# A change to a kernel

A Trainium2 kernel in raw Bass. Each change is traced through the code before it is run; then its result is given, and at the end why.

## The inputs

From the reference program:

~~~python
kernel_name = 'mk_adaln_d1_jaxref_r8_0d29f3'
_drawn_inputs = setup_inputs
def setup_inputs(seed: int=0):
    np.random.seed(seed)
    _w = jnp.asarray
    def _L0_attn_setup():
        import jax, jax.numpy as jnp
        import numpy as np
        EPS = 1.1920929e-07
        def _rms(x):
            return x * jax.lax.rsqrt(jnp.mean(x * x, axis=-1, keepdims=True) + EPS)
        key = jax.random.key(seed)
        k0, k1, k2, k3 = jax.random.split(key, 4)
        B, S, D, DFF = (4, 256, 256, 1024)
        x = jax.random.normal(k0, (B, S, D), dtype=jnp.float32)
        w_qkv = jax.random.normal(k1, (3 * D, D), dtype=jnp.float32) * 0.02
        w_swiglu = jax.random.normal(k2, (2 * DFF, D), dtype=jnp.float32) * 0.02
        w_out = jax.random.normal(k3, (D, DFF), dtype=jnp.float32) * 0.02
        return {'x': x, 'w_qkv': w_qkv, 'w_swiglu': w_swiglu, 'w_out': w_out}
    _L0_attn_in = _L0_attn_setup()
    def _L0_ffn_setup():
        import jax, jax.numpy as jnp
        import numpy as np
        DIM_IN = 256
        DIM_HIDDEN = 1024
        key = jax.random.key(seed)
        k_x, k_g, k_u, k_d = jax.random.split(key, 4)
        s_in = 1.0 / np.sqrt(DIM_IN)
        s_hid = 1.0 / np.sqrt(DIM_HIDDEN)
        x = jax.random.normal(k_x, (4, 256, DIM_IN), dtype=jnp.float32)
        w_gate = jax.random.uniform(k_g, (DIM_HIDDEN, DIM_IN), jnp.float32, -s_in, s_in)
        w_up = jax.random.uniform(k_u, (DIM_HIDDEN, DIM_IN), jnp.float32, -s_in, s_in)
        w_down = jax.random.uniform(k_d, (DIM_IN, DIM_HIDDEN), jnp.float32, -s_hid, s_hid)
        return {'x': x, 'w_gate': w_gate, 'w_up': w_up, 'w_down': w_down}
    _L0_ffn_in = _L0_ffn_setup()
    _L0_c = _w((lambda *s: np.random.randn(*s).astype(np.float32) * 0.05)(1, 256))
    _L0_wmod = _w((lambda *s: np.random.randn(*s).astype(np.float32) * 0.05)(256, 6 * 256) * 256 ** (-0.5))
    _d = {'L0_attn_x': _L0_attn_in['x'], 'L0_attn_w_qkv': _L0_attn_in['w_qkv'], 'L0_attn_w_swiglu': _L0_attn_in['w_swiglu'], 'L0_attn_w_out': _L0_attn_in['w_out'], 'L0_ffn_w_gate': _L0_ffn_in['w_gate'], 'L0_ffn_w_up': _L0_ffn_in['w_up'], 'L0_ffn_w_down': _L0_ffn_in['w_down'], 'L0_c': _L0_c, 'L0_wmod': _L0_wmod}
    _x0 = _d['L0_attn_x']
    _d['L0_attn_x'] = jax.random.normal(jax.random.fold_in(jax.random.key(seed), 1), (1, 2048, 256), dtype=_x0.dtype)
    del _x0
    return _d
def setup_inputs(seed=0):
    import zlib
    import numpy as np
    out = dict(_drawn_inputs(seed))
    spreads = {}
    factors = {'L0_attn_w_qkv': 8.0,
     'L0_attn_w_swiglu': 8.0,
     'L0_attn_w_out': 8.0,
     'L0_ffn_w_gate': 8.0,
     'L0_ffn_w_up': 8.0,
     'L0_ffn_w_down': 8.0}
    for name, (base, spread) in spreads.items():
        noise = np.random.default_rng([zlib.crc32(name.encode()), seed]).standard_normal(out[name].shape)
        drawn = base * np.exp(spread * noise) if base else spread * noise
        out[name] = jnp.asarray(drawn.astype(out[name].dtype))
    for name, factor in factors.items():
        out[name] = (out[name] * factor).astype(out[name].dtype)
    return out
~~~

## The kernel

This version passes the check below. Parts that the changes do not touch are left out, as marked.

~~~python
import concourse.bass as bass
from concourse import mybir
from contextlib import ExitStack
P = 128
S, D, F = 2048, 256, 1024
CH = 512
NC = S // CH
TT = CH // P
KD = D // P
J = F // P
LN_EPS = 1e-05
RMS_EPS = 1.1920929e-07
CUM_EPS = 1e-06
GATE_MIN = 0.25
MIX, FFN = 0, 1
# ... lines 16 to 24 left out
SCAN_IN = {0: 1, 2: 2, 4: 3}
# ... lines 26 to 38 left out
def turn(what, which):
    return TRANSIT.index((what, which))
def adaln_kernel(nc, x_d, c_d, wmod_d, wqkv_d, wmix_up_d, wmix_out_d, wffn_up_d, wffn_down_d, out_d):
# ... lines 42 to 44 left out
    with ctx:
        at = [(nc.sbuf_base + 63) // 64 * 64]
        names = {}
        def place(name, shape, dt, offset=None):
            size = 4
            for n in shape[1:]:
                size *= n
            if offset is None:
                offset = at[0]
                at[0] += (size + 31) // 32 * 32
                assert at[0] <= nc.sbuf_usable_end, (name, at[0])
            names[name] = offset
            return nc.alloc_sbuf_tensor_at(name, shape, dt, offset=offset)
# ... lines 58 to 61 left out
        wqkv_hi, wqkv_lo, wqkv_raw = split_pair("wqkv", [P, 3, KD, D])
        up_hi, up_lo, up_raw, down_hi, down_lo, down_raw = ([None, None] for _ in range(6))
# ... lines 64 to 66 left out
        tok = place("tok", [P, NC, TT, D], f32)
        h_tok = place("h_tok", [P, TT, D], f32)
        hs_tok = place("hs_tok", [P, TT, D], f32)
# ... lines 70 to 75 left out
        q_fm, k_fm, v_fm = (place(n, [P, KD, CH], f32) for n in ("q_fm", "k_fm", "v_fm"))
        sq_q = place("sq_q", [P, KD, CH], f32, offset=names["hs_tok"])
        sq_k = place("sq_k", [P, KD, CH], f32, offset=names["h_tok"])
        sq_k0 = place("sq_k0", [P, KD, CH], f32, offset=names["x2_tok"])
        ss_hi, ss_lo = (place(n, [P, 2, CH], f32r) for n in ("ss_hi", "ss_lo"))
# ... lines 81 to 83 left out
        wmod = place("wmod", [P, KD, 6 * D], f32, offset=names["hid_hi"])
        assert names["hid_lo"] == names["hid_hi"] + HS_SLOTS * CH * 4 and KD * 6 * D == 2 * HS_SLOTS * CH
        mod_scale, mod_shift, gate_tok = (place(n, [P, D], f32) for n in ("mod_scale", "mod_shift", "gate_tok"))
        ident = place("ident", [P, P], f32)
        ones_r = place("ones_r", [P, P], f32r)
        ones = place("ones", [P, P], f32, offset=names["x2_hi"])
        silu_c = place("silu_c", [P, KD], f32)
        silu_c_wide = place("silu_c_wide", [P, KD, P], f32, offset=names["x2_lo"])
# ... lines 92 to 95 left out
        stats = place("stats", [P, TT, 6], f32)
        mean_var = place("mean_var", [P, TT, 2], f32)
        rstd = place("rstd", [P, TT], f32)
        stats2 = place("stats2", [P, TT, 6], f32)
        mean_var2 = place("mean_var2", [P, TT, 2], f32)
        rstd2 = place("rstd2", [P, TT], f32)
        h_sum = place("h_sum", [P, TT], f32)
        h_rms = place("h_rms", [P, TT], f32)
# ... lines 104 to 109 stand in the diff
        gate_ps = [pb(f"gate_ps{n}") for n in range(2)]
        up_ps = [pb(f"up_ps{n}") for n in range(2)]
        out_ps = [pb(f"out_ps{n}") for n in range(KD)]
        tr_ps = [pb(f"tr_ps{n}") for n in range(2)]
        r_q = sq_q[:, 0, :]
        def k_squares(c):
            return sq_k0 if c == 0 else sq_k
# ... lines 117 to 123 stand in the diff
        silu_c_ok, wide_ok = sem("silu_c_ok"), sem("wide_ok")
        mod_ps_ok, mod_ok, col_sb_ok, cols_ok = (sem(n) for n in ("mod_ps_ok", "mod_ok", "col_sb_ok", "cols_ok"))
        sum_full, sum_free = sem("sum_full"), sem("sum_free")
        dve_step, pool_step, act_step = sem("dve_step"), sem("pool_step"), sem("act_step")
        wqkv_hi_ok, wqkv_lo_ok = sem("wqkv_hi_ok"), sem("wqkv_lo_ok")
        w_hi_ok = [sem(f"w_hi_ok{layer}") for layer in (MIX, FFN)]
# ... lines 130 to 141 stand in the diff
            sem(n) for n in ("gate_full", "up_full", "silu_ok", "hid_ok", "hid_hi_ok", "hid_lo_ok", "down_done"))
# ... lines 143 to 154 stand in the diff
                link(engine.tensor_scalar(ss_hi[:, n, :], sq[:, 0, :], 1.0, 0.0, ALU.mult, ALU.add))
                engine.tensor_tensor(ss_lo[:, n, :], sq[:, 0, :], ss_hi[:, n, :].bitcast(f32), ALU.subtract).then_inc(ss_ok, 1)
        def split_lo(engine, wait_ge, layer, j):
            wait_ge(w_hi_ok[layer], 2 * j + 2)
            for hi, lo, raw in ((up_hi, up_lo, up_raw), (down_hi, down_lo, down_raw)):
                engine.tensor_tensor(lo[layer][:, j], raw[layer][:, j], hi[layer][:, j].bitcast(f32), ALU.subtract).then_inc(w_lo_ok[layer][j], 1)
        def y_low(engine, wait_ge, c):
            if c >= 1:
                wait_ge(up_full, J * (BLOCKS.index((MIX, c - 1)) + 1))
            for f in range(KD):
                wait_ge(y_hi_ok, KD * c + f + 1)
                engine.tensor_tensor(y_lo[:, f, :], v_fm[:, f, :], y_hi[:, f, :].bitcast(f32), ALU.subtract).then_inc(y_lo_ok, 1)
        block = ctx.enter_context(nc.Block())
        @block.sync
# ... lines 169 to 183 stand in the diff
            for c in range(2, NC):
                sp.dma_start(tok[:, c], tok_v[:, c]).then_inc(tok_in[c], 16)
            out_v = out_d.rearrange("a (c t p) d -> p (a c) t d", p=P, t=TT)
            for c in range(NC):
                for f in range(2):
                    sp.wait_ge(tr_free[f], turn("back", BLOCKS.index((FFN, c))) + 1)
                    sp.dma_start(out_v[:, c, 2 * f:2 * f + 2], tok[:, c, 2 * f:2 * f + 2]).then_inc(stored, 16)
# ... lines 191 to 209 stand in the diff
                            col = m * D + f * P
                            last = nc.tensor.matmul(up_ps[0][:, m * KD + f:m * KD + f + 1], wmod[:, k, col:col + P],
                                                    silu_c[:, k:k + 1], start=k == 0, stop=k == KD - 1)
                last.then_inc(mod_ps_ok, 1)
            def transit_transpose(what, which, src):
                n = turn(what, which)
                for f in range(KD):
                    if n >= 1:
                        pe.wait_ge(tr_free[f], n)
                    for t in range(TT):
# ... lines 220 to 226 stand in the diff
                transit_transpose("x", c, x2_tok)
            def transit_back(b):
                n = turn("back", b)
                pe.wait_ge(out_taken, KD * (b + 1))
                for g in range(2):
                    pe.wait_ge(tr_free[g], n)
                    for u in range(2):
                        for f in range(KD):
                            col = (u * KD + f) * P
# ... lines 236 to 242 stand in the diff
                    for f in range(KD):
# ... lines 244 to 250 stand in the diff
                        nc.tensor.matmul(tr_ps[f][:, :], wqkv_hi[:, part, k, cols_f], h_hi[:, k, :], start=k == 0, stop=False)
# ... lines 252 to 265 stand in the diff
            def hidden_tile(t):
                b, j = divmod(t, J)
                layer, c = BLOCKS[b]
                src_hi, src_lo = (y_hi, y_lo) if layer == MIX else (x2_hi, x2_lo)
                if j == 0:
                    pe.wait_ge(y_lo_ok if layer == MIX else x2_lo_ok, KD * (c + 1))
# ... lines 272 to 274 left out
                for which, bank, taken, full in ((1, gate_ps[t % 2], silu_ok, gate_full), (0, up_ps[t % 2], hid_ok, up_full)):
                    if t >= 2:
                        pe.wait_ge(taken, t - 1)
                    for k in range(KD):
                        nc.tensor.matmul(bank[:, :], hi[:, j, k, which, :], src_hi[:, k, :], start=k == 0, stop=False)
                        nc.tensor.matmul(bank[:, :], hi[:, j, k, which, :], src_lo[:, k, :], start=False, stop=False)
                        last = nc.tensor.matmul(bank[:, :], lo[:, j, k, which, :], src_hi[:, k, :], start=False, stop=k == KD - 1)
                    last.then_inc(full, 1)
            def down_tile(t):
# ... lines 284 to 292 left out
                for f in range(KD):
                    cols_f = slice(f * P, (f + 1) * P)
                    nc.tensor.matmul(out_ps[f][:, :], hi[:, j, cols_f], hid_hi[:, s, :], start=j == 0, stop=False)
# ... lines 296 to 312 stand in the diff
                b, j = divmod(t, J)
                hidden_tile(t)
                if t >= LAG:
# ... lines 316 to 344 left out
                else:
                    if j == 2:
                        transit_back(b - 1)
                    if j == 6 and BLOCKS[b - 1][0] == MIX:
                        transit_x(BLOCKS[b - 1][1])
            for t in range(NB * J - LAG, NB * J):
                down_tile(t)
# ... lines 352 to 363 stand in the diff
                    act.wait_ge(y_ok, KD * c)
# ... lines 365 to 403 stand in the diff
                    act.wait_ge(den_ok, KD * c + f + 1)
                    nc.scalar.activation(k_fm[:, f, :], q_fm[:, f, :], ACT.Ln).then_inc(ln_ok, 1)
                    act.wait_ge(ln_ok, KD * c + f + 1)
                    nc.scalar.activation(k_fm[:, f, :], k_fm[:, f, :], ACT.Exp, scale=-1.0).then_inc(guess_ok, 1)
            def y_high(c):
                if c >= 1:
                    act.wait_ge(up_full, J * (BLOCKS.index((MIX, c - 1)) + 1))
                for f in range(KD):
# ... lines 412 to 423 stand in the diff
                layer, c = BLOCKS[b]
                if b >= 1:
                    act.wait_ge(tr_full[1], turn("back", b - 1) + 1)
# ... lines 427 to 430 left out
                act.wait_ge(down_done, J * (b + 1))
# ... lines 432 to 434 left out
            def take_x(c):
                n = turn("x", c)
                for f in range(KD):
                    act.wait_ge(tr_full[f], n + 1)
                    nc.scalar.activation(x2_fm[:, f, :], tr_ps[f][:, :], ACT.Identity, scale=cols[:, 4, f:f + 1],
                                         bias=cols[:, 3, f:f + 1]).then_inc(tr_free[f], 1)
# ... lines 441 to 445 left out
            def split_hi(layer, j):
                nc.scalar.activation(up_hi[layer][:, j], up_raw[layer][:, j], ACT.Copy).then_inc(w_hi_ok[layer], 1)
                nc.scalar.activation(down_hi[layer][:, j], down_raw[layer][:, j], ACT.Copy).then_inc(w_hi_ok[layer], 1)
            def silu_tile(t):
# ... lines 450 to 452 left out
                nc.scalar.activation(hid[:, t % 2, :], gate_ps[t % 2][:, :], ACT.Silu).then_inc(silu_ok, 1)
            def hi_tile(t):
                act.wait_ge(hid_ok, t + 1)
                if t >= HS_SLOTS:
                    act.wait_ge(down_done, t - HS_SLOTS + 1)
                nc.scalar.activation(hid_hi[:, t % HS_SLOTS, :], hid[:, t % 2, :], ACT.Copy).then_inc(hid_hi_ok, 1)
            act.wait_ge(c_in, 16)
# ... lines 460 to 485 stand in the diff
                b, j = divmod(t, J)
                if t < NB * J:
                    silu_tile(t)
# ... lines 489 to 492 left out
                if b == 0:
                    if j == 0:
                        take_h(1)
                    if j == 1:
                        take_squares("k", 1)
                        take_squares("q", 1)
                    if j == 2:
                        take_v(1)
# ... lines 501 to 507 stand in the diff
                        exp_q(SCAN_IN[b])
                    if j == SCAN_AT[b] + 3:
                        nc.scalar.preload_act_table_set(LN_EXP)
# ... lines 511 to 540 left out
        def _(dve):
            steps = [0]
            def link(ins):
# ... lines 544 to 549 stand in the diff
                link(last)
                for t in range(TT):
                    last = nc.vector.bn_aggr(mv[:, t, :], st[:, t, :])
                last.then_inc(done, 1)
            def normalise(dst, src, mv, rs, rs_ok, n, done):
                dve.wait_ge(rs_ok, n)
                for t in range(TT):
                    last = nc.vector.tensor_scalar(dst[:, t, :], src[:, t, :], mv[:, t, 0:1], rs[:, t:t + 1], ALU.subtract, ALU.mult)
                last.then_inc(done, 1)
            def ln1_stats(c):
                dve.wait_ge(tok_in[c], 16)
                token_stats(tok[:, c], stats, mean_var, stats_ok)
# ... lines 562 to 598 stand in the diff
                if layer == MIX:
                    dve.wait_ge(resid_ok, c + 1)
                for g in range(2):
                    dve.wait_ge(tr_full[g], n + 1)
                    rows = tok[:, c, 2 * g:2 * g + 2, :].rearrange("p t d -> p (t d)")
                    nc.vector.tensor_tensor(rows, tr_ps[g][:, :], rows, ALU.add).then_inc(tr_free[g], 1)
# ... lines 605 to 614 left out
            def take_x(c):
                for f in range(KD):
                    dve.wait_ge(x2_hi_ok, KD * c + f + 1)
                    nc.vector.tensor_tensor(x2_lo[:, f, :], x2_fm[:, f, :], x2_hi[:, f, :].bitcast(f32), ALU.subtract).then_inc(x2_lo_ok, 1)
            def mul_tile(t):
                dve.wait_ge(silu_ok, t + 1)
                dve.wait_ge(up_full, t + 1)
                nc.vector.tensor_tensor(hid[:, t % 2, :], up_ps[t % 2][:, :], hid[:, t % 2, :], ALU.mult).then_inc(hid_ok, 1)
            def lo_tile(t):
                dve.wait_ge(hid_hi_ok, t + 1)
                s = t % HS_SLOTS
# ... lines 626 to 631 stand in the diff
            link(nc.vector.memset(ones[:, :], 1.0))
            nc.vector.memset(minus_half[:, :], -0.5).then_inc(consts, 1)
# ... lines 634 to 658 stand in the diff
                link(nc.vector.tensor_scalar(dst, src, GATE_MIN, None, ALU.max))
                link(nc.vector.scalar_tensor_tensor(out=dst, in0=src, scalar=-1.0, in1=dst, op0=ALU.mult, op1=ALU.max))
# ... lines 661 to 675 stand in the diff
            link(gate_of(cols[:, 2, :], col_m[:, 2, :], col_t[:, 0, :]))
            link(gate_of(cols[:, 5, :], col_m[:, 5, :], col_t[:, 1, :]))
            nc.vector.tensor_copy(cols[:, 3, :], col_m[:, 3, :])
            nc.vector.tensor_scalar(cols[:, 4, :], col_m[:, 4, :], 1.0, None, ALU.add).then_inc(cols_ok, 1)
            for t in range(NB * J + 1):
# ... lines 681 to 687 left out
                if b in SCAN_IN:
                    c = SCAN_IN[b]
                    if b == 0 and j == 0:
                        take_h(c)
# ... lines 692 to 704 stand in the diff
                    if j < 4:
                        split_lo(nc.vector, dve.wait_ge, MIX, j + 4)
# ... lines 707 to 723 left out
        def _(pool):
            steps = [0]
            def link(ins):
                steps[0] += 1
                ins.then_inc(pool_step, 1)
                pool.wait_ge(pool_step, steps[0])
# ... lines 730 to 732 left out
            def token_rstd(c):
                pool.wait_ge(stats_ok, c + 1)
                power_of(rstd[:, :], mean_var[:, :, 1], 1.0, LN_EPS, rstd_ok)
            def token_rstd2(c):
                pool.wait_ge(stats2_ok, c + 1)
                power_of(rstd2[:, :], mean_var2[:, :, 1], 1.0, LN_EPS, rstd2_ok)
            def token_rms(c):
# ... lines 740 to 746 stand in the diff
                nc.gpsimd.tensor_tensor(h_tok[:, :, :], h_tok[:, :, :], wide, ALU.add).then_inc(h_ok, 1)
            def scale_by_rms(c):
                pool.wait_ge(h_rms_ok, c + 1)
                for t in range(TT):
                    last = nc.gpsimd.tensor_scalar(hs_tok[:, t, :], h_tok[:, t, :], h_rms[:, t:t + 1], 0.0, ALU.mult, ALU.add)
# ... lines 752 to 780 stand in the diff
                if b in PROJECT_IN:
                    c = PROJECT_IN[b]
                    token_rstd(c)
# ... lines 784 to 792 left out
                    sums_of_squares(nc.gpsimd, pool.wait_ge, link, c)
                    if b == 1:
# ... lines 795 to 801 stand in the diff
def kernel(L0_attn_x, L0_attn_w_qkv, L0_attn_w_swiglu, L0_attn_w_out, L0_ffn_w_gate, L0_ffn_w_up, L0_ffn_w_down, L0_c, L0_wmod):
    import numpy as np
# ... lines 804 to 819 left out
    ins = [nc.dram_tensor(n, a.shape, f32, kind="ExternalInput").ap() for n, a in arrays.items()]
# ... lines 821 to 823 left out
~~~

## The check

Each version is built for the chip and then run in the instruction-level simulator with its race detector on. The run must end, and the outputs must be finite and agree with the reference within bounds. A version can fail by a data race, a semaphore race, a deadlock, NaN or inf, wrong values, a read of memory that it has not written, or a refusal by the build. The simulator fills memory that was never written with NaN and refuses most reads of bytes that still belong to an earlier tile. The race detector takes semaphore waits and drains, with what follows from them, as order. Queue order serves between TensorE's matmuls and transposes, except in the row-tile case below; on another engine it does not order a compute instruction's write after an earlier compute instruction's read, whatever the distance. It also counts as data races, when nothing orders them, two engines on one PSUM bank and 32-partition quadrant, reads included; two matmuls from different row tiles of one tiling mode into one bank and quadrant; and two Pool instructions in which different Q7 cores both read or both write the same 16 partitions, the cores being counted from each operand's start partition. A wait on an engine's compute instruction covers its earlier compute instructions. Most reads of SBUF or PSUM bytes last written under another tensor's name are refused, padding included.

## Change 1, to the kernel above

~~~diff
--- before.py
+++ after.py
@@ -104,6 +104,7 @@
         minus_half = place("minus_half", [P, TT], f32)
         one_col = place("one_col", [P, 1], f32)
         eps_col = place("eps_col", [P, 1], f32)
+        ln_eps_col = place("ln_eps_col", [P, 1], f32)
         carry = place("carry", [P, 2, KD], f32)
         def pb(name):
             return ctx.enter_context(nc.psum_tensor(name, [P, CH], f32))
@@ -117,7 +118,7 @@
         def sem(name):
             return ctx.enter_context(nc.semaphore(name))
         c_in, wqkv_in = sem("c_in"), sem("wqkv_in")
-        wmod_in = [sem(f"wmod_in{n}") for n in range(2)]
+        wmod_in = [sem(f"wmod_in{n}") for n in range(4)]
         tok_in = [sem(f"tok_in{n}") for n in range(NC)]
         up_in, down_in = ([sem(f"{n}_in{layer}") for layer in (MIX, FFN)] for n in ("up", "down"))
         consts, ident_ok, ones_ok = sem("consts"), sem("ident_ok"), sem("ones_ok")
@@ -130,12 +131,15 @@
         w_lo_ok = [[sem(f"w_lo_ok{layer}_{j}") for j in range(J)] for layer in (MIX, FFN)]
         stats_ok, rstd_ok, norm_ok = sem("stats_ok"), sem("rstd_ok"), sem("norm_ok")
         h_ok, h_sum_ok, h_rms_ok, hs_ok = sem("h_ok"), sem("h_sum_ok"), sem("h_rms_ok"), sem("hs_ok")
+        gated_ok = sem("gated_ok")
         resid_ok = sem("resid_ok")
         tr_full = [sem(f"tr_full{n}") for n in range(2)]
         tr_free = [sem(f"tr_free{n}") for n in range(2)]
         h_hi_ok, h_lo_ok = sem("h_hi_ok"), sem("h_lo_ok")
         sq_ok, ss_ok, qkv_ok = sem("sq_ok"), sem("ss_ok"), sem("qkv_ok")
-        rk_ok, rq_ok, kn_ok, qn_ok, w_ok, e_ok = (sem(n) for n in ("rk_ok", "rq_ok", "kn_ok", "qn_ok", "w_ok", "e_ok"))
+        rk_ok, rq_ok, w_ok, e_ok, q_sum_ok = (sem(n) for n in ("rk_ok", "rq_ok", "w_ok", "e_ok", "q_sum_ok"))
+        kn_ok, qn_ok = ([sem(f"{n}{f}") for f in range(KD)] for n in ("kn_ok", "qn_ok"))
+        ng_ok = sem("ng_ok")
         den_ok, ln_ok, guess_ok = sem("den_ok"), sem("ln_ok"), sem("guess_ok")
         y_ok, y_hi_ok, y_lo_ok = (sem(n) for n in ("y_ok", "y_hi_ok", "y_lo_ok"))
         gate_full, up_full, silu_ok, hid_ok, hid_hi_ok, hid_lo_ok, down_done = (
@@ -143,12 +147,16 @@
         out_taken, x2_ok, stats2_ok, rstd2_ok = sem("out_taken"), sem("x2_ok"), sem("stats2_ok"), sem("rstd2_ok")
         x2_fm_ok, x2_hi_ok, x2_lo_ok = sem("x2_fm_ok"), sem("x2_hi_ok"), sem("x2_lo_ok")
         final_ok, stored = sem("final_ok"), sem("stored")
+        def h_ok_at(c, t=TT - 1):
+            return TT * c + t + 1 if c < 2 else TT * 2 + c - 1
+        def norm(engine, wait_ge, what, c, f):
+            wait_ge(rk_ok if what == "k" else rq_ok, c + 1)
+            dst, r, done = (k_fm, k_squares(c)[:, 0, :], kn_ok) if what == "k" else (q_fm, r_q, qn_ok)
+            engine.tensor_tensor(dst[:, f, :], dst[:, f, :], r, ALU.mult).then_inc(done[f], 1)
         def sums_of_squares(engine, wait_ge, link, c):
             for n, (what, sq) in enumerate((("k", k_squares(c)), ("q", sq_q))):
                 for f in range(KD):
                     wait_ge(tr_free[f], turn(what, c) + 1)
-                if c == 1:
-                    wait_ge(sum_full, n + 1)
                 if c >= 2:
                     wait_ge(tr_full[n], turn("s", c - 1) + 1)
                 link(engine.tensor_tensor(sq[:, 0, :], sq[:, 0, :], sq[:, 1, :], ALU.add))
@@ -169,15 +177,19 @@
         def _(sp):
             sp.dma_start(c_sb[:, :], c_d).then_inc(c_in, 16)
             tok_v = x_d.rearrange("a (c t p) d -> p (a c) t d", p=P, t=TT)
-            sp.dma_start(tok[:, 0], tok_v[:, 0]).then_inc(tok_in[0], 16)
-            sp.dma_start(wmod[:, :, 0:2 * D], wmod_d[:, :, 0:2 * D]).then_inc(wmod_in[0], 16)
+            sp.dma_start(wmod[:, :, D:2 * D], wmod_d[:, :, D:2 * D]).then_inc(wmod_in[0], 16)
+            for t in range(0, TT, 2):
+                sp.dma_start(tok[:, 0, t:t + 2], tok_v[:, 0, t:t + 2]).then_inc(tok_in[0], 16)
+            sp.dma_start(wmod[:, :, 0:D], wmod_d[:, :, 0:D]).then_inc(wmod_in[1], 16)
             sp.dma_start(wqkv_raw[:, :, :, :], wqkv_d).then_inc(wqkv_in, 16)
-            sp.dma_start(wmod[:, :, 2 * D:6 * D], wmod_d[:, :, 2 * D:6 * D]).then_inc(wmod_in[1], 16)
+            sp.dma_start(wmod[:, :, 2 * D:3 * D], wmod_d[:, :, 2 * D:3 * D]).then_inc(wmod_in[2], 16)
             sp.dma_start(tok[:, 1], tok_v[:, 1]).then_inc(tok_in[1], 16)
+            for js in (slice(0, 2), slice(2, J)):
+                sp.dma_start(up_raw[MIX][:, js], wmix_up_d[:, js]).then_inc(up_in[MIX], 16)
+                sp.dma_start(down_raw[MIX][:, js], wmix_out_d[:, js]).then_inc(down_in[MIX], 16)
+                if js.start == 0:
+                    sp.dma_start(wmod[:, :, 3 * D:6 * D], wmod_d[:, :, 3 * D:6 * D]).then_inc(wmod_in[3], 16)
             half = J // 2
-            for n in range(2):
-                sp.dma_start(up_raw[MIX][:, n * half:(n + 1) * half], wmix_up_d[:, n * half:(n + 1) * half]).then_inc(up_in[MIX], 16)
-            sp.dma_start(down_raw[MIX][:, :, :], wmix_out_d).then_inc(down_in[MIX], 16)
             for n in range(2):
                 sp.dma_start(up_raw[FFN][:, n * half:(n + 1) * half], wffn_up_d[:, n * half:(n + 1) * half]).then_inc(up_in[FFN], 16)
             sp.dma_start(down_raw[FFN][:, :, :], wffn_down_d).then_inc(down_in[FFN], 16)
@@ -191,19 +203,14 @@
             sp.wait_ge(stored, 16 * 2 * NC)
         @block.tensor
         def _(pe):
-            def modulation():
-                pe.wait_ge(wide_ok, KD)
-                pe.wait_ge(wmod_in[0], 16)
-                for m in (1, 0):
-                    for k in range(KD):
-                        last = nc.tensor.matmul(gate_ps[m][:, 0:D], silu_c_wide[:, k, :], wmod[:, k, m * D:(m + 1) * D], start=k == 0, stop=k == KD - 1)
-                    last.then_inc(mod_ps_ok, 1)
-            def modulation_gate():
-                pe.wait_ge(wmod_in[1], 16)
+            def modulation(m, part, bank):
+                pe.wait_ge(wmod_in[part], 16)
                 for k in range(KD):
-                    last = nc.tensor.matmul(up_ps[1][:, 0:D], silu_c_wide[:, k, :], wmod[:, k, 2 * D:3 * D], start=k == 0, stop=k == KD - 1)
+                    last = nc.tensor.matmul(bank[:, 0:D], silu_c_wide[:, k, :], wmod[:, k, m * D:(m + 1) * D], start=k == 0, stop=k == KD - 1)
                 last.then_inc(mod_ps_ok, 1)
             def modulation_columns():
+                pe.wait_ge(wmod_in[2], 16)
+                pe.wait_ge(wmod_in[3], 16)
                 for m in range(2, 6):
                     for f in range(KD):
                         for k in range(KD):
@@ -220,7 +227,7 @@
                         last = nc.tensor.transpose(tr_ps[f][:, t * P:(t + 1) * P], src[:, t, f * P:(f + 1) * P], ident[:, :])
                     last.then_inc(tr_full[f], 1)
             def transit_h(c):
-                pe.wait_ge(hs_ok, c + 1)
+                pe.wait_ge(hs_ok, c + 2)
                 transit_transpose("h", c, hs_tok)
             def transit_x(c):
                 pe.wait_ge(x2_ok, c + 1)
@@ -236,7 +243,7 @@
                             tt = 2 * g + u
                             last = nc.tensor.transpose(tr_ps[g][:, col:col + P], out_fm[:, f, tt * P:(tt + 1) * P], ident[:, :])
                     last.then_inc(tr_full[g], 1)
-            def project(what, c):
+            def project(what, c, tiles=range(KD)):
                 part = PARTS.index(what)
                 n = turn(what, c)
                 if what == "k":
@@ -244,7 +251,7 @@
                         pe.wait_ge(tr_free[f], turn("h", c) + 1)
                 if c == 0:
                     pe.wait_ge(wqkv_lo_ok, part + 1)
-                for f in range(KD):
+                for f in tiles:
                     pe.wait_ge(tr_free[f], n)
                     cols_f = slice(f * P, (f + 1) * P)
                     for k in range(KD):
@@ -252,14 +259,18 @@
                         nc.tensor.matmul(tr_ps[f][:, :], wqkv_hi[:, part, k, cols_f], h_lo[:, k, :], start=False, stop=False)
                         last = nc.tensor.matmul(tr_ps[f][:, :], wqkv_lo[:, part, k, cols_f], h_hi[:, k, :], start=False, stop=k == KD - 1)
                     last.then_inc(tr_full[f], 1)
-            def sum_first(f):
-                pe.wait_ge(ss_ok, f + 1)
-                nc.tensor.matmul(out_ps[f][:, :], ones_r[:, :], ss_hi[:, f, :], start=True, stop=False)
-                nc.tensor.matmul(out_ps[f][:, :], ones_r[:, :], ss_lo[:, f, :], start=False, stop=True).then_inc(sum_full, 1)
+            def sum_first_k():
+                for f in range(KD):
+                    pe.wait_ge(tr_free[f], turn("k", 0) + 1)
+                    last = nc.tensor.matmul(out_ps[0][:, :], ones[:, :], sq_k0[:, f, :], start=f == 0, stop=f == KD - 1)
+                last.then_inc(sum_full, 1)
+            def sum_first_q():
+                pe.wait_ge(q_sum_ok, 1)
+                nc.tensor.matmul(out_ps[1][:, :], ones[:, :], sq_q[:, 0, :], start=True, stop=True).then_inc(sum_full, 1)
             def sums(c):
                 n = turn("s", c)
                 for f in range(2):
-                    pe.wait_ge(ss_ok, 2 * c + f + 1)
+                    pe.wait_ge(ss_ok, 2 * (c - 1) + f + 1)
                     pe.wait_ge(tr_free[f], n)
                     nc.tensor.matmul(tr_ps[f][:, :], ones_r[:, :], ss_hi[:, f, :], start=True, stop=False)
                     nc.tensor.matmul(tr_ps[f][:, :], ones_r[:, :], ss_lo[:, f, :], start=False, stop=True).then_inc(tr_full[f], 1)
@@ -296,17 +307,21 @@
                     nc.tensor.matmul(out_ps[f][:, :], hi[:, j, cols_f], hid_lo[:, s, :], start=False, stop=False)
                     last = nc.tensor.matmul(out_ps[f][:, :], lo[:, j, cols_f], hid_hi[:, s, :], start=False, stop=j == J - 1)
                 last.then_inc(down_done, 1)
-            modulation()
+            pe.wait_ge(wide_ok, KD)
+            modulation(1, 0, gate_ps[1])
+            modulation(0, 1, gate_ps[0])
+            modulation(2, 2, up_ps[1])
             pe.wait_ge(ident_ok, 1)
             transit_h(0)
-            modulation_gate()
             project("k", 0)
-            project("q", 0)
+            project("q", 0, [0])
+            sum_first_k()
+            project("q", 0, [1])
+            project("v", 0, [0])
+            sum_first_q()
+            project("v", 0, [1])
+            modulation_columns()
             pe.wait_ge(ones_ok, 1)
-            sum_first(0)
-            project("v", 0)
-            sum_first(1)
-            modulation_columns()
             pe.wait_ge(mod_ok, 1)
             pe.wait_ge(col_sb_ok, 1)
             for t in range(NB * J):
@@ -352,12 +367,13 @@
             transit_back(NB - 1)
         @block.scalar
         def _(act):
+            act_steps = [0]
             def take_h(c):
                 n = turn("h", c)
                 for f in range(KD):
                     act.wait_ge(tr_full[f], n + 1)
                     nc.scalar.activation(h_hi[:, f, :], tr_ps[f][:, :], ACT.Copy).then_inc(h_hi_ok, 1)
-            def take_squares(what, c):
+            def take_squares(what, c, tiles=range(KD)):
                 dst, sq = (q_fm, sq_q) if what == "q" else (k_fm, k_squares(c))
                 n = turn(what, c)
                 if c >= 1 and what == "q":
@@ -365,39 +381,47 @@
                 if c >= 1 and what == "k":
                     act.wait_ge(y_ok, KD * c)
                     act.wait_ge(resid_ok, c + 1)
-                for f in range(KD):
+                for f in tiles:
                     act.wait_ge(tr_full[f], n + 1)
                     nc.scalar.activation(dst[:, f, :], tr_ps[f][:, :], ACT.Copy).then_inc(qkv_ok, 1)
                     nc.scalar.activation(sq[:, f, :], tr_ps[f][:, :], ACT.Square).then_inc(tr_free[f], 1)
-            def take_v(c):
+            def take_v(c, tiles=range(KD)):
                 n = turn("v", c)
                 if c >= 1:
                     act.wait_ge(y_lo_ok, KD * c)
-                for f in range(KD):
+                for f in tiles:
                     act.wait_ge(tr_full[f], n + 1)
                     nc.scalar.activation(v_fm[:, f, :], tr_ps[f][:, :], ACT.Copy).then_inc(tr_free[f], 1)
-            def rms_factors(c):
-                r_k = k_squares(c)[:, 0, :]
-                for f, r, done in ((0, r_k, rk_ok), (1, r_q, rq_ok)):
-                    if c == 0:
-                        act.wait_ge(sum_full, f + 1)
-                        nc.scalar.activation(r, out_ps[f][:, :], ACT.Ln, scale=1.0 / D, bias=eps_col[:, :]).then_inc(sum_free, 1)
-                        act.wait_ge(sum_free, f + 1)
-                    else:
-                        n = turn("s", c)
-                        act.wait_ge(tr_full[f], n + 1)
-                        nc.scalar.activation(r, tr_ps[f][:, :], ACT.Ln, scale=1.0 / D, bias=eps_col[:, :]).then_inc(tr_free[f], 1)
-                        act.wait_ge(tr_free[f], n + 1)
-                    nc.scalar.activation(r, r, ACT.Exp, scale=-0.5).then_inc(done, 1)
-                    if c == 0 and f == 0:
-                        take_v(0)
+            def rms_factor(c, f):
+                r, done = ((k_squares(c)[:, 0, :], rk_ok), (r_q, rq_ok))[f]
+                if c == 0:
+                    act.wait_ge(sum_full, f + 1)
+                    nc.scalar.activation(r, out_ps[f][:, :], ACT.Ln, scale=1.0 / D, bias=eps_col[:, :]).then_inc(sum_free, 1)
+                    act.wait_ge(sum_free, f + 1)
+                else:
+                    n = turn("s", c)
+                    act.wait_ge(tr_full[f], n + 1)
+                    nc.scalar.activation(r, tr_ps[f][:, :], ACT.Ln, scale=1.0 / D, bias=eps_col[:, :]).then_inc(tr_free[f], 1)
+                    act.wait_ge(tr_free[f], n + 1)
+                nc.scalar.activation(r, r, ACT.Exp, scale=-0.5).then_inc(done, 1)
+            def token_power(dst, src, by, plus, done):
+                nc.scalar.activation(dst, src, ACT.Ln, scale=by, bias=plus).then_inc(act_step, 1)
+                act_steps[0] += 1
+                act.wait_ge(act_step, act_steps[0])
+                nc.scalar.activation(dst, dst, ACT.Exp, scale=-0.5).then_inc(done, 1)
+            def token_rstd(c):
+                act.wait_ge(stats_ok, c + 1)
+                token_power(rstd[:, :], mean_var[:, :, 1], 1.0, ln_eps_col[:, :], rstd_ok)
+            def token_rms(c):
+                act.wait_ge(h_sum_ok, c + 1)
+                token_power(h_rms[:, :], h_sum[:, :], 1.0 / D, eps_col[:, :], h_rms_ok)
             def exp_k(c):
                 for f in range(KD):
-                    act.wait_ge(kn_ok, KD * c + f + 1)
+                    act.wait_ge(kn_ok[f], c + 1)
                     nc.scalar.activation(k_fm[:, f, :], k_fm[:, f, :], ACT.Exp).then_inc(w_ok, 1)
             def exp_q(c):
                 for f in range(KD):
-                    act.wait_ge(qn_ok, KD * c + f + 1)
+                    act.wait_ge(qn_ok[f], c + 1)
                     nc.scalar.activation(q_fm[:, f, :], q_fm[:, f, :], ACT.Exp, scale=-1.0).then_inc(e_ok, 1)
             def recip_guess(c):
                 for f in range(KD):
@@ -412,12 +436,11 @@
                     act.wait_ge(y_ok, KD * c + f + 1)
                     nc.scalar.activation(y_hi[:, f, :], v_fm[:, f, :], ACT.Copy).then_inc(y_hi_ok, 1)
             def h_squares(c):
-                act.wait_ge(h_ok, 1 if c == 0 else c + 2)
                 if c >= 1:
-                    act.wait_ge(qn_ok, KD * c)
+                    for f in range(KD):
+                        act.wait_ge(qn_ok[f], c)
                 for t in range(TT):
-                    if c == 0 and t == TT // 2:
-                        act.wait_ge(h_ok, 2)
+                    act.wait_ge(h_ok, h_ok_at(c, t))
                     last = nc.scalar.activation(hs_tok[:, t, :], h_tok[:, t, :], ACT.Square, accum_out=h_sum[:, t:t + 1])
                 last.then_inc(h_sum_ok, 1)
             def take_out(b):
@@ -460,26 +483,38 @@
             nc.scalar.activation(silu_c[:, :], c_sb[:, :], ACT.Silu).then_inc(silu_c_ok, 1)
             nc.scalar.preload_act_table_set(LN_EXP)
             act.wait_ge(consts, 1)
+            token_rstd(0)
             h_squares(0)
+            token_rms(0)
+            act.wait_ge(h_rms_ok, 1)
+            for t in range(TT // 2, TT):
+                last = nc.scalar.activation(hs_tok[:, t, :], h_tok[:, t, :], ACT.Copy, scale=h_rms[:, t:t + 1])
+            last.then_inc(hs_ok, 1)
             act.wait_ge(wqkv_in, 16)
             for part in range(3):
                 nc.scalar.activation(wqkv_hi[:, part], wqkv_raw[:, part], ACT.Copy).then_inc(wqkv_hi_ok, 1)
             take_h(0)
+            token_rstd(1)
             take_squares("k", 0)
-            take_squares("q", 0)
-            rms_factors(0)
+            take_squares("q", 0, [0])
+            rms_factor(0, 0)
+            take_squares("q", 0, [1])
+            take_v(0, [0])
             exp_k(0)
+            rms_factor(0, 1)
+            take_v(0, [1])
             exp_q(0)
+            act.wait_ge(up_in[MIX], 32)
+            act.wait_ge(down_in[MIX], 32)
+            for j in range(J // 2):
+                split_hi(MIX, j)
             act.wait_ge(mod_ps_ok, 4)
             nc.scalar.activation(col_sb[:, 2 * KD:], up_ps[0][:, 2 * KD:6 * KD], ACT.Copy).then_inc(col_sb_ok, 1)
-            act.wait_ge(up_in[MIX], 32)
-            act.wait_ge(down_in[MIX], 16)
-            for j in range(J // 2):
-                split_hi(MIX, j)
             recip_guess(0)
+            h_squares(1)
+            token_rms(1)
             nc.scalar.preload_act_table_set(SILU)
             y_high(0)
-            h_squares(1)
             for j in range(J // 2, J):
                 split_hi(MIX, j)
             for t in range(NB * J + 1):
@@ -501,7 +536,8 @@
                 if b in SCAN_IN:
                     if j == SCAN_AT[b]:
                         nc.scalar.preload_act_table_set(LN_EXP)
-                        rms_factors(SCAN_IN[b])
+                        rms_factor(SCAN_IN[b], 0)
+                        rms_factor(SCAN_IN[b], 1)
                     if j == SCAN_AT[b] + 1:
                         nc.scalar.preload_act_table_set(LN_EXP)
                         exp_k(SCAN_IN[b])
@@ -544,6 +580,23 @@
                 steps[0] += 1
                 ins.then_inc(dve_step, 1)
                 dve.wait_ge(dve_step, steps[0])
+            def later(ins):
+                steps[0] += 1
+                ins.then_inc(dve_step, 1)
+            def settle():
+                dve.wait_ge(dve_step, steps[0])
+            def modulated_norm(c):
+                for t in range(TT):
+                    later(nc.vector.scalar_tensor_tensor(out=h_tok[:, t, :], in0=tok[:, c, t, :], scalar=mean_var[:, t, 0:1],
+                                                         in1=mod_scale[:, :], op0=ALU.subtract, op1=ALU.mult))
+                if c == 0:
+                    dve.wait_ge(mod_ps_ok, 2)
+                    later(nc.vector.tensor_copy(mod_shift[:, :], gate_ps[0][:, 0:D]))
+                settle()
+                dve.wait_ge(rstd_ok, c + 1)
+                for t in range(TT):
+                    nc.vector.scalar_tensor_tensor(out=h_tok[:, t, :], in0=h_tok[:, t, :], scalar=rstd[:, t:t + 1],
+                                                   in1=mod_shift[:, :], op0=ALU.mult, op1=ALU.add).then_inc(h_ok, 1)
             def token_stats(src, st, mv, done):
                 for t in range(TT):
                     last = nc.vector.bn_stats(st[:, t, :], src[:, t, :])
@@ -562,37 +615,37 @@
             def ln1_normalise(c):
                 dve.wait_ge(resid_ok, c)
                 if c >= 2:
-                    dve.wait_ge(kn_ok, KD * c)
+                    for f in range(KD):
+                        dve.wait_ge(kn_ok[f], c)
                 normalise(h_tok, tok[:, c], mean_var, rstd, rstd_ok, c + 1, norm_ok)
             def take_h(c):
                 for f in range(KD):
                     dve.wait_ge(h_hi_ok, KD * c + f + 1)
                     nc.vector.tensor_tensor(h_lo[:, f, :], tr_ps[f][:, :], h_hi[:, f, :].bitcast(f32), ALU.subtract).then_inc(tr_free[f], 1)
-            def k_norm(c):
-                dve.wait_ge(rk_ok, c + 1)
-                r_k = k_squares(c)[:, 0, :]
-                for f in range(KD):
-                    nc.vector.tensor_tensor(k_fm[:, f, :], k_fm[:, f, :], r_k, ALU.mult).then_inc(kn_ok, 1)
-            def scan(c, f):
+            def scan_w(c, f):
                 dve.wait_ge(w_ok, KD * c + f + 1)
-                link(nc.vector.tensor_tensor(v_fm[:, f, :], v_fm[:, f, :], k_fm[:, f, :], ALU.mult))
+                link(nc.vector.scalar_tensor_tensor(out=v_fm[:, f, :], in0=v_fm[:, f, :], scalar=-1.0, in1=k_fm[:, f, :],
+                                                    op0=ALU.mult, op1=ALU.mult))
                 link(nc.vector.tensor_tensor_scan(k_fm[:, f, :], one_col[:, :].to_broadcast([P, CH]), k_fm[:, f, :],
                                                   carry[:, 0, f:f + 1], ALU.mult, ALU.add))
+            def scan(c, f):
+                scan_w(c, f)
                 link(nc.vector.tensor_tensor_scan(v_fm[:, f, :], one_col[:, :].to_broadcast([P, CH]), v_fm[:, f, :],
                                                   carry[:, 1, f:f + 1], ALU.mult, ALU.add))
-                nc.vector.tensor_copy(carry[:, 0, f:f + 1], k_fm[:, f, CH - 1:CH])
-                link(nc.vector.tensor_copy(carry[:, 1, f:f + 1], v_fm[:, f, CH - 1:CH]))
+                later(nc.vector.tensor_copy(carry[:, 0, f:f + 1], k_fm[:, f, CH - 1:CH]))
+                later(nc.vector.tensor_copy(carry[:, 1, f:f + 1], v_fm[:, f, CH - 1:CH]))
             def denominator(c, f):
                 dve.wait_ge(e_ok, KD * c + f + 1)
                 nc.vector.scalar_tensor_tensor(out=q_fm[:, f, :], in0=q_fm[:, f, :], scalar=1.0, in1=k_fm[:, f, :],
                                                op0=ALU.add, op1=ALU.mult).then_inc(den_ok, 1)
-            def reciprocal(c, f):
+            def newton_factor(c, f):
                 dve.wait_ge(guess_ok, KD * c + f + 1)
-                link(nc.vector.tensor_tensor(q_fm[:, f, :], q_fm[:, f, :], k_fm[:, f, :], ALU.mult))
-                link(nc.vector.scalar_tensor_tensor(out=q_fm[:, f, :], in0=q_fm[:, f, :], scalar=-2.0, in1=k_fm[:, f, :],
-                                                    op0=ALU.add, op1=ALU.mult))
-                nc.vector.scalar_tensor_tensor(out=v_fm[:, f, :], in0=v_fm[:, f, :], scalar=-1.0, in1=q_fm[:, f, :],
-                                               op0=ALU.mult, op1=ALU.mult).then_inc(y_ok, 1)
+                later(nc.vector.tensor_tensor(q_fm[:, f, :], q_fm[:, f, :], k_fm[:, f, :], ALU.mult))
+            def quotient(c, f):
+                dve.wait_ge(ng_ok, KD * c + f + 1)
+                settle()
+                nc.vector.scalar_tensor_tensor(out=v_fm[:, f, :], in0=q_fm[:, f, :], scalar=-2.0, in1=v_fm[:, f, :],
+                                               op0=ALU.add, op1=ALU.mult).then_inc(y_ok, 1)
             def take_back(b):
                 layer, c = BLOCKS[b]
                 n = turn("back", b)
@@ -626,6 +679,7 @@
                 nc.vector.tensor_tensor(hid_lo[:, s, :], hid[:, t % 2, :], hid_hi[:, s, :].bitcast(f32), ALU.subtract).then_inc(hid_lo_ok, 1)
             nc.vector.memset(one_col[:, :], 1.0)
             nc.vector.memset(eps_col[:, :], RMS_EPS)
+            nc.vector.memset(ln_eps_col[:, :], LN_EPS)
             nc.vector.memset(carry[:, 0, :], CUM_EPS)
             nc.vector.memset(carry[:, 1, :], 0.0)
             nc.vector.memset(ones_r[:, :].bitcast(f32), 1.0).then_inc(ones_ok, 1)
@@ -634,25 +688,23 @@
             dve.wait_ge(silu_c_ok, 1)
             for k in range(KD):
                 nc.vector.tensor_scalar(silu_c_wide[:, k, :], ones[:, :], silu_c[:, k:k + 1], None, ALU.mult).then_inc(wide_ok, 1)
-            dve.wait_ge(tok_in[0], 16)
-            token_stats(tok[:, 0], stats, mean_var, stats_ok)
-            normalise(h_tok, tok[:, 0], mean_var, rstd, rstd_ok, 1, norm_ok)
+            for t in range(TT):
+                if t % 2 == 0:
+                    dve.wait_ge(tok_in[0], 16 * (t // 2 + 1))
+                later(nc.vector.bn_stats(stats[:, t, :], tok[:, 0, t, :]))
+            settle()
+            for t in range(TT):
+                last = nc.vector.bn_aggr(mean_var[:, t, :], stats[:, t, :])
+            last.then_inc(stats_ok, 1)
             dve.wait_ge(mod_ps_ok, 1)
-            link(nc.vector.tensor_scalar(mod_scale[:, :], gate_ps[1][:, 0:D], 1.0, None, ALU.add))
-            for g in range(2):
-                half_h = h_tok[:, g * TT // 2:(g + 1) * TT // 2, :]
-                link(nc.vector.tensor_tensor(half_h, half_h, mod_scale[:, :].unsqueeze(1).to_broadcast([P, TT // 2, D]), ALU.mult))
-                if g == 0:
-                    dve.wait_ge(mod_ps_ok, 2)
-                    link(nc.vector.tensor_copy(mod_shift[:, :], gate_ps[0][:, 0:D]))
-                nc.vector.tensor_tensor(half_h, half_h, mod_shift[:, :].unsqueeze(1).to_broadcast([P, TT // 2, D]), ALU.add).then_inc(h_ok, 1)
+            later(nc.vector.tensor_scalar(mod_scale[:, :], gate_ps[1][:, 0:D], 1.0, None, ALU.add))
+            settle()
+            dve.wait_ge(stats_ok, 1)
+            modulated_norm(0)
             dve.wait_ge(h_rms_ok, 1)
-            for t in range(TT):
+            for t in range(TT // 2):
                 last = nc.vector.tensor_scalar(hs_tok[:, t, :], h_tok[:, t, :], h_rms[:, t:t + 1], None, ALU.mult)
             last.then_inc(hs_ok, 1)
-            for part in range(3):
-                dve.wait_ge(wqkv_hi_ok, part + 1)
-                nc.vector.tensor_tensor(wqkv_lo[:, part], wqkv_raw[:, part], wqkv_hi[:, part].bitcast(f32), ALU.subtract).then_inc(wqkv_lo_ok, 1)
             take_h(0)
             def gate_of(dst, src, tmp):
                 link(nc.vector.tensor_scalar(tmp, src, 0.0, 2.0, ALU.is_ge, ALU.mult))
@@ -661,15 +713,26 @@
                 return nc.vector.scalar_tensor_tensor(out=dst, in0=tmp, scalar=-1.0, in1=dst, op0=ALU.add, op1=ALU.mult)
             dve.wait_ge(mod_ps_ok, 3)
             gate_of(gate_tok[:, :], up_ps[1][:, 0:D], out_fm[:, 0, 0:D]).then_inc(mod_ok, 1)
+            dve.wait_ge(hs_ok, 2)
+            dve.wait_ge(mod_ok, 1)
+            nc.vector.tensor_tensor(h_tok[:, :, :], h_tok[:, :, :], gate_tok[:, :].unsqueeze(1).to_broadcast([P, TT, D]),
+                                    ALU.mult).then_inc(gated_ok, 1)
             ln1_stats(1)
-            sums_of_squares(nc.vector, dve.wait_ge, link, 0)
-            ln1_normalise(1)
-            k_norm(0)
+            dve.wait_ge(resid_ok, 1)
+            dve.wait_ge(stats_ok, 2)
+            modulated_norm(1)
             for f in range(KD):
-                scan(0, f)
-                denominator(0, f)
+                dve.wait_ge(tr_free[f], turn("q", 0) + 1)
+            nc.vector.tensor_tensor(sq_q[:, 0, :], sq_q[:, 0, :], sq_q[:, 1, :], ALU.add).then_inc(q_sum_ok, 1)
+            norm(nc.vector, dve.wait_ge, "k", 0, 0)
+            scan(0, 0)
+            norm(nc.vector, dve.wait_ge, "q", 0, 1)
+            scan(0, 1)
+            denominator(0, 0)
+            denominator(0, 1)
             for f in range(KD):
-                reciprocal(0, f)
+                newton_factor(0, f)
+                quotient(0, f)
             y_low(nc.vector, dve.wait_ge, 0)
             dve.wait_ge(col_sb_ok, 1)
             col_m = col_sb[:, :].rearrange("p (m f) -> p m f", f=KD)
@@ -692,13 +755,15 @@
                     if b == 0 and j == 1:
                         sums_of_squares(nc.vector, dve.wait_ge, link, c)
                     if j == SCAN_AT[b]:
-                        k_norm(c)
+                        norm(nc.vector, dve.wait_ge, "k", c, 0)
+                        norm(nc.vector, dve.wait_ge, "q", c, 1)
                     for f in range(KD):
                         if j == SCAN_AT[b] + 1 + f:
                             scan(c, f)
                             denominator(c, f)
                         if j == SCAN_AT[b] + 3:
-                            reciprocal(c, f)
+                            newton_factor(c, f)
+                            quotient(c, f)
                 if j == J - 1 and b + 1 in PROJECT_IN:
                     ln1_stats(PROJECT_IN[b + 1])
                 if b == 0:
@@ -740,7 +805,7 @@
                 pool.wait_ge(h_sum_ok, c + 1)
                 power_of(h_rms[:, :], h_sum[:, :], 1.0 / D, RMS_EPS, h_rms_ok)
             def modulate(c):
-                pool.wait_ge(norm_ok, c + 1)
+                pool.wait_ge(norm_ok, c - 1)
                 wide = mod_scale[:, :].unsqueeze(1).to_broadcast([P, TT, D])
                 link(nc.gpsimd.tensor_tensor(h_tok[:, :, :], h_tok[:, :, :], wide, ALU.mult))
                 wide = mod_shift[:, :].unsqueeze(1).to_broadcast([P, TT, D])
@@ -752,29 +817,30 @@
                 last.then_inc(hs_ok, 1)
             def residual(c):
                 pool.wait_ge(mod_ok, 1)
-                pool.wait_ge(hs_ok, c + 1)
+                pool.wait_ge(hs_ok, c + 2)
                 wide = gate_tok[:, :].unsqueeze(1).to_broadcast([P, TT, D])
                 link(nc.gpsimd.tensor_tensor(h_tok[:, :, :], h_tok[:, :, :], wide, ALU.mult))
                 nc.gpsimd.tensor_tensor(tok[:, c], tok[:, c], h_tok[:, :, :], ALU.add).then_inc(resid_ok, 1)
-            def q_norm(c):
-                pool.wait_ge(rq_ok, c + 1)
-                for f in range(KD):
-                    nc.gpsimd.tensor_tensor(q_fm[:, f, :], q_fm[:, f, :], r_q, ALU.mult).then_inc(qn_ok, 1)
+            def guess_times_num(c):
+                for f in range(KD):
+                    pool.wait_ge(guess_ok, KD * c + f + 1)
+                    nc.gpsimd.tensor_tensor(v_fm[:, f, :], v_fm[:, f, :], k_fm[:, f, :], ALU.mult).then_inc(ng_ok, 1)
             link(nc.gpsimd.memset(ident[:, :], 0.0))
             nc.gpsimd.affine_select(out=ident[:, :], in_=ident[:, :], compare_op=ALU.not_equal, fill=1.0, base=0,
                                     pattern=[[-1, P]], channel_multiplier=1).then_inc(ident_ok, 1)
             pool.wait_ge(consts, 1)
-            token_rstd(0)
-            token_rms(0)
-            residual(0)
-            token_rstd(1)
-            q_norm(0)
+            for part in range(3):
+                pool.wait_ge(wqkv_hi_ok, part + 1)
+                nc.gpsimd.tensor_tensor(wqkv_lo[:, part], wqkv_raw[:, part], wqkv_hi[:, part].bitcast(f32), ALU.subtract).then_inc(wqkv_lo_ok, 1)
+            pool.wait_ge(gated_ok, 1)
+            nc.gpsimd.tensor_tensor(tok[:, 0], tok[:, 0], h_tok[:, :, :], ALU.add).then_inc(resid_ok, 1)
+            norm(nc.gpsimd, pool.wait_ge, "k", 0, 1)
+            norm(nc.gpsimd, pool.wait_ge, "q", 0, 0)
             split_lo(nc.gpsimd, pool.wait_ge, MIX, 0)
-            modulate(1)
+            guess_times_num(0)
             split_lo(nc.gpsimd, pool.wait_ge, MIX, 1)
+            scale_by_rms(1)
             split_lo(nc.gpsimd, pool.wait_ge, MIX, 2)
-            token_rms(1)
-            scale_by_rms(1)
             split_lo(nc.gpsimd, pool.wait_ge, MIX, 3)
             residual(1)
             for b in range(NB):
@@ -795,7 +861,9 @@
                         for j in range(4, J):
                             split_lo(nc.gpsimd, pool.wait_ge, FFN, j)
                 elif b in SCAN_IN:
-                    q_norm(SCAN_IN[b])
+                    norm(nc.gpsimd, pool.wait_ge, "k", SCAN_IN[b], 1)
+                    norm(nc.gpsimd, pool.wait_ge, "q", SCAN_IN[b], 0)
+                    guess_times_num(SCAN_IN[b])
                     y_low(nc.gpsimd, pool.wait_ge, SCAN_IN[b])
                 if b not in PROJECT_IN and b >= 1 and BLOCKS[b - 1][0] == MIX:
                     token_rstd2(BLOCKS[b - 1][1])
~~~

### Trace

1. Hunks in order.
- `ln_eps_col` [P,1] is added; `wmod_in` grows from 2 to 4.
- New `gated_ok`, `q_sum_ok`, `ng_ok`; `kn_ok`/`qn_ok` become one semaphore per f.
- `h_ok_at` and a shared `norm` are added; the c == 1 `sum_full` wait leaves `sums_of_squares`.
- SP: wmod in four pieces, tok[:,0] in two, mix weights in two slices.
- PE: `modulation(m, part, bank)`, `project` with tiles, `sum_first_k`/`sum_first_q` as plain f32 matmuls into out_ps, `ss_ok` count shifted, `hs_ok` count c + 2.
- ACT: tiles for `take_squares`/`take_v`, `rms_factor` split, `token_rstd`/`token_rms` on ACT, half of the hs scaling, start reordered.
- DVE: `later`/`settle`, `modulated_norm`, `scan_w`, `newton_factor`, `quotient`, start reordered.
- Pool: wqkv_lo, residual 0, norms, `guess_times_num`; `modulate` waits `norm_ok` at c - 1.

2. DMA counts. tok[:,0] arrives in two pieces, 16 each; DVE waits `16 * (t // 2 + 1)`, so t = 0 waits 16 and t = 2 waits 32. Can 16 be met by a mixture of both DMAs' engine completions? The Trainium skill's DMA page, on why a DMA increments by 16, says two DMAs in flight sharing one semaphore allow exactly that: the second's early increments can fill the count before the first has landed. The passing code had no such intermediate wait on tok_in[0]: it had one DMA. For `up_in[MIX]`/`down_in[MIX]`, ACT waits 32. The `tok_in[0]` wait at 16 therefore stays open as a semaphore-race candidate: both DMAs come from SP with no wait between them. Whether the simulator completes DMAs of a single queue piecewise is not shown.

3. First layer norm. DVE runs bn_stats under `later`, then `settle`, then bn_aggr with `stats_ok`. ACT `token_rstd(0)` waits `stats_ok` 1, writes rstd by Ln with `ln_eps_col` (memset before `consts`, which ACT awaits), waits `act_step`, then Exp. DVE `modulated_norm(0)` waits `rstd_ok` 1 after `settle`. RAW on h_tok and mod_shift is closed by that `settle`. Whether left-out ACT lines also count on `act_step` cannot be seen.

4. h_ok. c = 0 gives 4, c = 1 gives 8, each later chunk 1. `h_ok_at(0,0)` = 1, `h_ok_at(1,3)` = 8, `h_ok_at(2)` = 9, which matches `modulate(2)` making the ninth. norm_ok: the first `ln1_normalise` is now c = 2, so `norm_ok, c - 1` = 1 matches.

5. hs_tok for c = 0. DVE writes tiles 0 and 1, ACT 2 and 3, each adding 1 to `hs_ok`; PE waits 2. ACT squares into hs_tok are complete before either overwrites, by `h_rms_ok` 1. The in-place gate multiply on h_tok waits `hs_ok` 2, covering both readers. Pool adds to tok[:,0] after `gated_ok`, and `modulated_norm(1)` rewrites h_tok after `resid_ok` 1. h_rms is rewritten by `token_rms(1)` after `h_ok` 8, itself after DVE's `hs_ok` 2 wait, so the earlier scale reads are ordered.

6. PE sums. `sum_first_k` reads `ones` (DVE memset, covered by `wide_ok`) and sq_k0 (ACT, covered by tr_free at turn k + 1). Its result goes to out_ps[0], and ACT overwrites sq_k0[:,0] after `sum_full` 1. `sum_first_q` waits `q_sum_ok` 1. Is there a cycle? `q_sum_ok` needs DVE through `modulated_norm(1)`, which needs `rstd_ok` 2 from ACT after `take_h(0)` and `resid_ok` 1 from Pool after wqkv_lo and gating; it also needs q squares of both tiles. ACT reaches q tile 1 after `rms_factor(0, 0)`, which needs only `sum_full` 1. No cycle closes.

7. v_fm at c = 0. The ACT order is: `take_v(0, [0])`, `exp_k(0)`, `rms_factor(0, 1)`, `take_v(0, [1])`, `exp_q(0)`. The DVE order is: norm k 0, `scan(0, 0)`, norm q 1, `scan(0, 1)`, then the denominators. Which wait protects v_fm[:, f]?
- `scan_w(0, 0)` waits `w_ok` ≥ 1, from exp_k tile 0. ACT's `take_v(0, [0])` is earlier on ACT, so that wait covers it.
- `scan_w(0, 1)` waits `w_ok` ≥ 2, from exp_k tile 1. That comes before `take_v(0, [1])` in ACT's program, so it covers nothing of v_fm[:, 1].
- The norm q in between waits `rq_ok` ≥ 1, from the Exp of `rms_factor(0, 1)`, again earlier than `take_v(0, [1])`.

8. Other paths tested. DVE's last tr_free waits before the scans are at `turn("q", 0) + 1`, the q evacuation; take_v increments the next one. `link` waits only on `dve_step`. `e_ok`, from `exp_q(0)` after take_v, is first awaited in `denominator(0, 0)`, which now stands after both scans. No Pool wait appears between. The old order ran `take_v(0)` whole inside `rms_factors` before `exp_k(0)`, so `w_ok` used to cover both tiles.
So ACT's Copy into v_fm[:, 1, :] and DVE's in-place `scalar_tensor_tensor` on v_fm[:, 1, :] are unordered: a read and write against a write.

9. Which symptom? If DVE came first it would read bytes never written. DVE however runs the multiply, two scans and norm q before that point, while ACT needs one Copy after rq_ok; the write probably lands first in time. The race detector asks for semaphore order, which is missing on every schedule.

10. Remaining places. The c ≥ 1 path: take_v is called in the projection block, before SCAN_AT's exp_k, so `w_ok` covers it. `guess_times_num` waits `guess_ok`, after `den_ok`, after the scans; `quotient` waits `ng_ok` and `settle`. Signs: v holds the negated sum, times guess, times (den·guess − 2): positive, as before. `ss_ok` first used at c = 1 with 2(c − 1) + f + 1 matches the dropped c = 0 pass. Per-f `kn_ok`/`qn_ok` counts of c + 1 have one writer engine each.

11. Forecast: the missing order on v_fm[:, 1] is certain from the printed lines and ranks first; the shared `tok_in[0]` count is second, as a semaphore race only possible. A data race is expected.

Verdict before the run: it fails with a data race (chance of passing: 5 in 100).

### Result

The version failed with a semaphore race.

~~~text
SemaphoreRace: DVE (I-2753) waits for semaphore $106 tok_in0 >= 16, which can be met by SP (I-118) (incremented it to 16) and also by SP (I-119) (incremented it to 32): on hardware the wait may pass after either.
~~~

## Trying a fix

Step 2 found this: I-118 and I-119 are the two `tok[:, 0]` loads, and DVE's I-2753 is the `t == 0` wait for 16. Each load needs its own semaphore. The separate `v_fm[:, 1]` gap of steps 7 and 8 also needs a wait before `scan(0, 1)`.

~~~diff
--- before.py
+++ after.py
@@ -120,5 +120,5 @@
         c_in, wqkv_in = sem("c_in"), sem("wqkv_in")
         wmod_in = [sem(f"wmod_in{n}") for n in range(4)]
-        tok_in = [sem(f"tok_in{n}") for n in range(NC)]
+        tok_in = [sem(f"tok_in{n}") for n in range(NC + 1)]
         up_in, down_in = ([sem(f"{n}_in{layer}") for layer in (MIX, FFN)] for n in ("up", "down"))
         consts, ident_ok, ones_ok = sem("consts"), sem("ident_ok"), sem("ones_ok")
@@ -180,5 +180,5 @@
             sp.dma_start(wmod[:, :, D:2 * D], wmod_d[:, :, D:2 * D]).then_inc(wmod_in[0], 16)
             for t in range(0, TT, 2):
-                sp.dma_start(tok[:, 0, t:t + 2], tok_v[:, 0, t:t + 2]).then_inc(tok_in[0], 16)
+                sp.dma_start(tok[:, 0, t:t + 2], tok_v[:, 0, t:t + 2]).then_inc(tok_in[0 if t == 0 else NC], 16)
             sp.dma_start(wmod[:, :, 0:D], wmod_d[:, :, 0:D]).then_inc(wmod_in[1], 16)
             sp.dma_start(wqkv_raw[:, :, :, :], wqkv_d).then_inc(wqkv_in, 16)
@@ -691,5 +691,5 @@
             for t in range(TT):
                 if t % 2 == 0:
-                    dve.wait_ge(tok_in[0], 16 * (t // 2 + 1))
+                    dve.wait_ge(tok_in[0 if t == 0 else NC], 16)
                 later(nc.vector.bn_stats(stats[:, t, :], tok[:, 0, t, :]))
             settle()
@@ -728,4 +728,5 @@
             scan(0, 0)
             norm(nc.vector, dve.wait_ge, "q", 0, 1)
+            dve.wait_ge(tr_free[1], turn("v", 0) + 1)
             scan(0, 1)
             denominator(0, 0)
~~~

Each half of chunk 0 now has its own count of 16, so neither load can satisfy the other's wait. The `tr_free[1]` wait orders ACT's copy before the in-place multiply; that copy needs only `rq_ok`'s predecessors and PE's v tile, so no cycle closes. One more semaphore is used. The remaining risk is a fault hidden in left-out lines, such as another use of `act_step`; a pass is likelier than not. Chance of passing: 80 in 100.

The patched version passed the check.

The pass confirms that separate counts for the two halves remove the reported race, in the simulator and not on a chip. The patch cures it and keeps both loads in flight together, so nothing of the change is given up. The wait before `scan(0, 1)` supplies the order that steps 7 and 8 found missing, but no run reported that gap and none tested the hunk alone.

## Why change 1 failed

The Trainium skill's DMA page has up to 16 engines each add 1 as their share lands, so a second DMA's early increments can fill a wait meant for the first. An increment that a wait did not count is safe if ordered after the wait or after the counted increments; here it was neither. Before the change one DMA incremented `tok_in[0]`. A chip is exposed too; that has not been run.

The trace in hindsight. Step 2 held the reported cause: it quoted the wait at 16, the two DMAs without a wait and the page's rule, then left the matter open because "Whether the simulator completes DMAs of a single queue piecewise is not shown". The rule needed no such knowledge: with both loads in flight, an intermediate value of their shared count does not show that either has landed. Step 11 then ranked it "only possible" beneath the `v_fm` race, although the unsafe wait is equally certain from the printed lines and stands earlier in DVE's program.

The second fault, steps 7 to 9, holds in the printed code: `w_ok` at 2 comes from `exp_k(0)`, which ACT issues before `take_v(0, [1])`. Likely the check would have met it once the semaphore alone was separated.

To carry over. When several DMAs, or other instructions, add to one semaphore, check every wait below the full total: if an increment that the wait does not count could fill the count instead, and is ordered neither after that wait nor after the increments it counts, the wait can be met by the wrong one. Treat that as a certain fault when ranking, not as a timing possibility.
